# A change to a kernel

A Trainium2 kernel in raw Bass. Each change is traced through the code before it is run; then its result is given, and at the end why.

## The inputs

From the reference program:

~~~python
kernel_name = 'mk_vit_tower_d1_tok_img1024_r4_9b05f6'
~~~

The reference program's inputs, by name, type and shape:

~~~text
x: float32 [32, 3, 96, 96]
L0_tok_W: float32 [256, 768]
L0_tok_b: float32 [256]
L0_tok_cls_token: float32 [1, 1, 256]
L0_tok_pos_embedding: float32 [1, 37, 256]
L0_attn_Wq: float32 [256, 256]
L0_attn_bq: float32 [256]
L0_attn_Wk: float32 [256, 256]
L0_attn_bk: float32 [256]
L0_attn_Wv: float32 [256, 256]
L0_attn_bv: float32 [256]
L0_attn_Wo: float32 [256, 256]
L0_attn_bo: float32 [256]
L0_attn_gamma: float32 [256]
L0_attn_beta: float32 [256]
L0_ffn_switch_w: float32 [256, 8]
L0_ffn_switch_b: float32 [8]
L0_ffn_w1: float32 [8, 256, 1024]
L0_ffn_b1: float32 [8, 1024]
L0_ffn_w2: float32 [8, 1024, 256]
L0_ffn_b2: float32 [8, 256]
~~~

## The kernel

This version passes the check below. Parts that the changes do not touch are left out, as marked.

~~~python
import numpy as np
import concourse.bass as bass
from concourse import mybir
from contextlib import ExitStack
IMAGES, EMBED, PATCH, SIDE, CHANNELS = 32, 256, 16, 96, 3
GRID = SIDE // PATCH
TOKENS = GRID * GRID + 1
PIXELS = CHANNELS * PATCH * PATCH
PER = 3
GROUPS = -(-IMAGES // PER)
T = PER * TOKENS
ROWS = IMAGES * TOKENS
HEADS, HEAD = 16, 16
EXPERTS, HIDDEN = 8, 1024
P = 128
KP, KE, KH = PIXELS // P, EMBED // P, HIDDEN // P
STRIP, STRIPS = 32, 4
BLOCKS = (ROWS + (STRIP - 1) * EXPERTS) // STRIP
QUADS = -(-BLOCKS // STRIPS)
REGION = ROWS
# ... lines 21 to 26 stand in the diff
THRESH = 1
TABLE = {}
def _columns():
    at = 0
    for name, n in (("even", 1), ("odd", 1), ("trash_out", 1), ("descending", EXPERTS),
                    ("first_slot", EXPERTS), ("valid", GROUPS), ("trash_slot", GROUPS), ("token", GROUPS),
                    ("block", BLOCKS), ("block_row", BLOCKS), ("region_row", EXPERTS),
                    ("threshold", EXPERTS * THRESH), ("upto", EXPERTS * EXPERTS), ("expert", EXPERTS)):
# ... lines 35 to 38 left out
def vit_layer(nc, patches, w_embed, position, first_row, w_qk, b_qk, w_v, w_o, rows4, w_switch, b_switch,
              b1, b2, experts, table, identity, masks, no_ids, out):
    f32, bf16, i32 = mybir.dt.float32, mybir.dt.bfloat16, mybir.dt.int32
    ALU, ACT, AX = mybir.AluOpType, mybir.ActivationFunctionType, mybir.AxisListType
    SCALE = float(HEAD) ** -0.5
    ds = bass.ds
    ctx = ExitStack()
    with ctx:
        def sb(name, cols, dt=f32, parts=P):
            return ctx.enter_context(nc.sbuf_tensor(name, [parts, cols], dt))
        def sem(name):
            return ctx.enter_context(nc.semaphore(name))
        MASK_COLS = 4 * T + T + P + T
        ARENA = 6 * KE * HIDDEN + RING * PAY + 4 * HIDDEN + KE * P + 3 * EMBED
        W = sb("expert_weights", EXPERTS * 2 * KE * HIDDEN)
# ... lines 54 to 64 left out
        source_rows = sb("source_rows", QUADS, i32)
        live = sb("live", QUADS)
        arena = sb("arena", ARENA)
        class Places:
            def __init__(self):
                self.at = 0
            def take(self, cols):
                self.at += cols
                assert self.at <= ARENA, self.at
                return arena[:, self.at - cols:self.at]
        tokens_phase, experts_phase = Places(), Places()
        w1_strip = [None] + [experts_phase.take(KE * HIDDEN) for _ in range(STRIPS - 1)]
        w2_strip = [None] + [experts_phase.take(KE * HIDDEN) for _ in range(STRIPS - 1)]
        gathered_rows = [experts_phase.take(PAY) for _ in range(RING)]
# ... lines 79 to 87 left out
        first_row_sb = tokens_phase.take(EMBED)
        attention_weights = tokens_phase.take(KE * HIDDEN)
# ... lines 90 to 94 left out
        rows4_sb = tokens_phase.take(4 * EMBED)
        bv, bo, gamma, beta = (rows4_sb[0:T, i * EMBED:(i + 1) * EMBED] for i in range(4))
        w_switch_sb = sb("w_switch_sb", KE * EXPERTS)
        b_switch_sb = sb("b_switch_sb", EXPERTS)
        masks_sb = tokens_phase.take(MASK_COLS // 2).bitcast(bf16)
        causal, earlier = masks_sb[0:T, 0:4 * T], masks_sb[0:T, 4 * T:5 * T]
        ones_b, ident_b = masks_sb[0:T, 5 * T:5 * T + P], masks_sb[0:T, 5 * T + P:6 * T + P]
        token_rows = tokens_phase.take(KE * HIDDEN)
        hidden, attn, attn_g = (token_rows[:, i * EMBED:j * EMBED] for i, j in (
            (0, IN_FLIGHT), (IN_FLIGHT, IN_FLIGHT + 1), (IN_FLIGHT + 1, IN_FLIGHT + 2)))
        normed = tokens_phase.take(EMBED)
        normedT = tokens_phase.take(KE * T)
        qT = tokens_phase.take(KE * T)
        kT = tokens_phase.take(2 * KE * T)
        values = [tokens_phase.take(VALUES) for _ in range(2)]
        big = tokens_phase.take(2 * HEADS * T)
        probs, probsT = big[:, 0:HEADS * T], big[:, HEADS * T:2 * HEADS * T]
        sums = sb("sums", HEADS)
        inverse = sb("inverse", HEADS)
# ... lines 114 to 120 stand in the diff
        var_eps = sb("var_eps", 3)
        rstd = sb("rstd", 3)
        exponent = sb("exponent", 3)
        top = sb("top", HEADS)
        best = sb("best", 4)
        negated = sb("negated", EXPERTS)
        numer = sb("numer", EXPERTS)
        picks = sb("picks", EXPERTS)
        onehot = sb("onehot", EXPERTS, bf16)
        rank = sb("rank", EXPERTS)
# ... lines 131 to 139 stand in the diff
        scratch = hidden_rows
        b1_turned = payload[1][0:EXPERTS * KH, 0:P]
        of_experts = sb("of_experts", 5 * EXPERTS)
        needs_i = sb("needs_i", 2 * EXPERTS, i32)
        of_quads = sb("of_quads", 4 * QUADS)
# ... lines 145 to 155 left out
        p_b1 = bank[7][0:EXPERTS * KH, 0:P]
        def col(name, parts=P, at=None):
            a, b = TABLE[name]
            if at is None:
                return tab[0:parts, a:b]
            return tab[0:parts, ds(a + at, 1)]
        EMBED_PIECES = 3
        w_embed_loaded = [sem(f"w_embed_loaded_{i}") for i in range(EMBED_PIECES)]
        embed_loaded, qk_loaded, attn_loaded, ffn_loaded = (
            sem("embed_loaded"), sem("qk_loaded"), sem("attn_loaded"), sem("ffn_loaded"))
        second_patches_loaded = sem("second_patches_loaded")
        patches_loaded, embedded, hidden_made = sem("patches_loaded"), sem("embedded"), sem("hidden_made")
        dve_ready = sem("dve_ready")
        a_stats, a_moments = sem("a_stats"), sem("a_moments")
        rstd_made, normed_made = sem("rstd_made"), sem("normed_made")
        var_eps_made = sem("var_eps_made")
        normed_turned, normedT_made = sem("normed_turned"), sem("normedT_made")
        k_made, v_made, k_copied, v_copied = sem("k_made"), sem("v_made"), sem("k_copied"), sem("v_copied")
        scored, top_found, probs_made = sem("scored"), sem("top_found"), sem("probs_made")
        probs_turned, probsT_made = sem("probs_turned"), sem("probsT_made")
        inverted, inverse_made, inverse_turned, inverseT_made, weighed, weightedT_made = (
            sem("inverted"), sem("inverse_made"), sem("inverse_turned"), sem("inverseT_made"),
            sem("weighed"), sem("weightedT_made"))
        projected, attn_made, c_stats, c_moments, attn_g_made = (
            sem("projected"), sem("attn_made"), sem("c_stats"), sem("c_moments"), sem("attn_g_made"))
        beta_added, residual_made, d_stats, d_moments = (
            sem("beta_added"), sem("residual_made"), sem("d_stats"), sem("d_moments"))
        normed2_made, normed2_turned, normed2T_made = (
# ... lines 184 to 194 stand in the diff
        w1_copied = [None] + [sem(f"w1_copied_{s}") for s in range(1, STRIPS - 1)]
        w1_loaded = [sem(f"w1_loaded_{half}") for half in range(2)]
        w2_copied = [None] + [sem(f"w2_copied_{s}") for s in range(1, STRIPS)]
        ffn_out, ffn_read, target_diff, target_made, result_made = (
            sem("ffn_out"), sem("ffn_read"), sem("target_diff"), sem("target_made"), sem("result_made"))
        b1_loaded, b2_loaded = ([sem(f"{name}_{i}") for i in range(n)] for name, n in (("b1_loaded", 2), ("b2_loaded", RING)))
        b1_turn, b1_copied, b1_written = sem("b1_turn"), sem("b1_copied"), sem("b1_written")
        constants_made = sem("constants_made")
# ... lines 203 to 210 stand in the diff
        WEIGHT_LOADS = 16
        ROUTE_STEPS = 6
        SOURCE_READY, TABLE_READY = 15, 19
        START_PRODUCTS, WAIT_PRODUCTS, FETCH_PRODUCTS = 8, 6, 17
        LAST = GROUPS + 4
        FULL = GROUPS
        def hidden_of(g):
            return hidden[0:T, ds(g % IN_FLIGHT * EMBED, EMBED)]
# ... lines 219 to 221 left out
        def runs(t, stage):
            return not isinstance(t, int) or 0 <= t - stage < GROUPS
        def later(g, n=1):
            return not isinstance(g, int) or g >= n
        def steps(eng, step, finish):
            for t in range(FULL):
                step(t, t % 2)
            step(GROUPS, GROUPS % 2)
            finish()
        G = GROUPS - 1
        assert (GROUPS - FULL) % 2 == 0 and G % 2 == 0
        def up_to(count):
            return min(count, GROUPS) if isinstance(count, int) else count
        def turns(q, ring):
            return 16 * (q // ring) + 16
# ... lines 237 to 242 left out
        def w1_of(e):
            return W[:, ds(e * KE * HIDDEN, KE * HIDDEN)]
        def w2_of(e):
            return W[:, ds(W2_AT + e * KE * HIDDEN, KE * HIDDEN)]
        def expert(eng, strip, q):
            at = strip * QUADS + q
            return eng.value_load(expert_in[0:1, at:at + 1], min_val=0, max_val=EXPERTS - 1)
        block = ctx.enter_context(nc.Block(no_gpsimd_drain=True))
        @block.sync
        def _(sp):
            sp.dma_start(patch_sb, patches[0, :, :]).then_inc(patches_loaded, 16)
            for i in range(EMBED_PIECES):
                piece = slice(i * KP * EMBED // EMBED_PIECES, (i + 1) * KP * EMBED // EMBED_PIECES)
                sp.dma_start(w_embed_sb[:, piece], w_embed[:, piece]).then_inc(w_embed_loaded[i], 16)
            sp.dma_start(position_sb[0:T, :], position).then_inc(embed_loaded, 16)
            sp.dma_start(first_row_sb[0:T, :], first_row).then_inc(embed_loaded, 16)
            sp.dma_start(ident[:, :], identity).then_inc(embed_loaded, 16)
            sp.dma_start(second_patches, patches[1, :, :]).then_inc(second_patches_loaded, 16)
            for dst, src in ((w_qk_sb, w_qk), (b_qk_sb, b_qk), (tab, table)):
                sp.dma_start(dst[:, :], src).then_inc(qk_loaded, 16)
            sp.dma_start(big[0:T, 0:masks_sb.shape[1]], masks).then_inc(qk_loaded, 16)
# ... lines 264 to 270 stand in the diff
                    .then_inc(patches_loaded, 16)
            each = W.shape[1] // WEIGHT_LOADS
# ... lines 273 to 288 stand in the diff
                if t >= spread:
                    load_weights(early + t - spread)
                elif t >= 1:
                    for n in range(early * (t - 1) // (spread - 1), early * t // (spread - 1)):
                        load_weights(n)
# ... lines 294 to 310 stand in the diff
                    if q:
                        sp.wait_ge(ffn_hidden, halves(q - 1, half))
                    sp.dma_start(w1_half(w1_strip[3], half),
# ... lines 314 to 321 stand in the diff
        def _(pool):
            def settled():
                pool.sem_inc(pool_passed)
            def inverse_deviations(t):
                for stage, moments_sem in ((0, a_moments), (3, c_moments), (4, d_moments)):
                    if runs(t, stage):
                        pool.wait_ge(moments_sem, t - stage + 1)
                        settled()
                for stage, used_sem in ((1, normed_made), (4, residual_made), (5, normed2_made)):
                    if runs(t, stage):
                        pool.wait_ge(used_sem, t - stage + 1)
                        settled()
                variance = moments[0:T, :].rearrange("p (i c) -> p i c", c=2)[:, :, 1]
                nc.gpsimd.tensor_scalar(var_eps[0:T, :], variance, EPS, None, ALU.add).then_inc(var_eps_made, 1)
                pool.wait_ge(var_eps_made, t + 1)
                settled()
                nc.gpsimd.tensor_tensor(rstd[0:T, :], var_eps[0:T, :], exponent[0:T, :], ALU.pow).then_inc(rstd_made, 1)
            def add_beta(g):
                pool.wait_ge(normed_made, g + 1)
# ... lines 341 to 411 stand in the diff
                    pool.wait_ge(hidden_read, halves(q - 2, 1))
                    settled()
                nc.gpsimd.indirect_dma_start(b1_rows[q % 2], None, b1_dram[:, :],
                                             bass.IndirectOffsetOnAxis(expert_of[:, q:q + 1], 0)) \
                    .then_inc(b1_loaded[q % 2], 16)
            def fetch_b2(q):
                pool.wait_ge(x_turned, q + 1)
                settled()
                nc.gpsimd.indirect_dma_start(gathered_rows[q % RING][:, EMBED:2 * EMBED], None, b2_table,
                                             bass.IndirectOffsetOnAxis(expert_of[:, q:q + 1], 0)) \
                    .then_inc(b2_loaded[q % RING], 16)
            def store(q):
                if q:
                    pool.wait_ge(stored, 16 * q)
                    settled()
                pool.wait_ge(target_made, q + 1)
                settled()
                pool.wait_ge(result_made, q + 1)
# ... lines 430 to 457 stand in the diff
                    fetch_b2(q + 1)
            store(QUADS - 2)
            store(QUADS - 1)
            pool.wait_ge(stored, 16 * QUADS)
        @block.scalar
        def _(act):
            def copy_q_and_k(g):
                act.wait_ge(k_made, g + 1)
                if later(g):
                    act.wait_ge(scored, 2 * g)
                for c in range(KE):
# ... lines 469 to 471 left out
                    for parity, name in enumerate(("even", "odd")):
                        to = (2 * c + parity) * T
                        ins = nc.scalar.activation(kT[:, to:to + T], p_k[:, at], ACT.Identity,
                                                   bias=k_bias[:, KE * parity + c:KE * parity + c + 1],
                                                   scale=col(name))
                ins.then_inc(k_copied, 1)
            def copy_probsT(g):
                if later(g):
# ... lines 480 to 515 left out
            def route_numer(g):
# ... lines 517 to 519 left out
                nc.scalar.activation(numer[0:T, :], negated[0:T, :], ACT.Exp, bias=best[0:T, 0:1], scale=-1.0,
                                     accum_out=best[0:T, 2:3]).then_inc(numer_made, 1)
# ... lines 522 to 547 left out
                route_numer(G)
            steps(act, step, finish)
# ... lines 550 to 557 stand in the diff
                nc.scalar.activation(w1_half(w1_strip[2], half), w1_half(w1_of(e), half), ACT.Copy) \
                    .then_inc(w1_copied[2], 1)
# ... lines 560 to 581 left out
            for q in range(QUADS):
# ... lines 583 to 597 left out
        def _(pe):
            mm, turn = nc.tensor.matmul, nc.tensor.transpose
            def keep_clock(products, tile=ident):
                for _ in range(products):
                    mm(bank[6][:, 0:P], tile[:, 0:P], tile[:, 0:P], start=True, stop=True)
            def embed(g):
# ... lines 604 to 606 left out
                else:
                    pe.wait_ge(patches_loaded, 16 * g if later(g) else 16)
# ... lines 609 to 673 left out
            def weigh(g, place):
                pe.wait_ge(v_copied, g + 1)
                if later(g):
# ... lines 677 to 689 left out
            def project_out(g):
                pe.wait_ge(weightedT_made, g + 1)
                for k in range(KE):
# ... lines 693 to 705 stand in the diff
                pe.wait_ge(normed2T_made, g + 1)
                for k in range(KE):
                    ins = mm(route_banks[other][1], n2T_places[other][:, k * T:(k + 1) * T],
                             w_switch_sb[:, k * EXPERTS:(k + 1) * EXPERTS],
                             start=(k == 0), stop=(k == KE - 1))
                ins.then_inc(logits_made, 1)
            def count(g, other=0):
                pe.wait_ge(route_steps, ROUTE_STEPS * g + 5)
                mm(route_banks[other][2], earlier, onehot[0:T, :], start=True, stop=True)
                mm(route_banks[other][3], ones_b, onehot[0:T, :], start=True, stop=True).then_inc(ranked, 1)
            def step(t, place):
# ... lines 717 to 739 left out
                if early:
                    keep_clock(WAIT_PRODUCTS)
# ... lines 742 to 748 stand in the diff
                    turn_normed(t)
                    turn(p_b1, b1_sb[:, :], ident[:, :]).then_inc(b1_turn, 1)
# ... lines 751 to 754 left out
            def finish():
                count(G - 3)
# ... lines 757 to 769 stand in the diff
            pe.wait_ge(dve_ready, 1)
            keep_clock(START_PRODUCTS, values[0])
# ... lines 772 to 779 stand in the diff
            def turn_rows(q):
                pe.wait_ge(gathered[q % RING], turns(q, RING))
                if q:
                    pe.wait_ge(xT_made, q)
                rows = gathered_rows[q % RING]
# ... lines 785 to 787 left out
            def first_layer(e, q):
                pe.wait_ge(xT_made, q + 1)
                for half in range(2):
# ... lines 791 to 795 left out
                    for k in range(KE):
                        at = k * HIDDEN + half * HIDDEN // 2
                        for strip in range(STRIPS):
                            if strip == 0:
                                w1 = W[:, ds(e * KE * HIDDEN + at, HIDDEN // 2)]
# ... lines 801 to 849 left out
        def _(dve):
            v = nc.vector
            def settled():
                dve.sem_inc(dve_passed)
            def mean(i):
                return moments[0:T, 2 * i:2 * i + 1]
            def row_stats(i, rows, made, g, stats_sem):
                dve.wait_ge(made, g + 1)
                settled()
                v.bn_stats(stats[0:T, 6 * i:6 * i + 6], rows).then_inc(stats_sem, 1)
            def row_moments(i, g, stats_sem, moments_sem):
                dve.wait_ge(stats_sem, g + 1)
                settled()
                v.bn_aggr(moments[0:T, 2 * i:2 * i + 2], stats[0:T, 6 * i:6 * i + 6]).then_inc(moments_sem, 1)
            def embed_rows(g):
                dve.wait_ge(embedded, g + 1)
                if later(g, IN_FLIGHT):
                    dve.wait_ge(payload_copied, 2 * (g - IN_FLIGHT) + 2)
                v.tensor_tensor(hidden_of(g), p_h, position_sb[0:T, :], ALU.add) \
                    .then_inc(hidden_made, 1)
            def inverse_deviations(t):
                if runs(t, 3):
                    scale_attention(t - 3)
                if runs(t, 2) and t <= GROUPS:
                    widen_inverse(t - 2)
                dve.wait_ge(rstd_made, t + 1)
            def normalize(g):
                if later(g):
# ... lines 878 to 887 stand in the diff
                dve.wait_ge(attn_g_made, g + 1)
                h = hidden_of(g)
                v.scalar_tensor_tensor(h, attn_g[0:T, :], rstd[0:T, 1:2], h, ALU.mult, ALU.add) \
                    .then_inc(residual_made, 1)
            def find_top(g, half):
                if half == 0 and later(g):
# ... lines 894 to 899 left out
            def copy_values(g, place):
                dve.wait_ge(v_made, g + 1)
                v.tensor_tensor(values[place][0:T, :].rearrange("p (h d) -> p h d", h=HEADS)[:, :, 0:HEAD],
                                p_v.rearrange("p (h d) -> p h d", h=HEADS),
                                bv.rearrange("p (h d) -> p h d", h=HEADS), ALU.add).then_inc(v_copied, 1)
            def invert(g):
                dve.wait_ge(probs_made, 4 * g + 4)
                if later(g):
                    dve.wait_ge(inverse_made, g)
                v.reciprocal(inverse[0:T, :], sums[0:T, :]).then_inc(inverted, 1)
            def widen_inverse(g):
                dve.wait_ge(inverted, g + 1)
                if later(g):
# ... lines 913 to 915 left out
            def divide(g):
                dve.wait_ge(inverseT_made, g + 1)
                if later(g):
                    dve.wait_ge(projected, g)
                v.tensor_tensor(weightedT[:, :], p_oT, inverseT[:, :], ALU.mult).then_inc(weightedT_made, 1)
            def attention_rows(g):
                dve.wait_ge(projected, g + 1)
                v.tensor_tensor(attn[0:T, :], p_y, bo, ALU.add).then_inc(attn_made, 1)
            def scale_attention(g):
                dve.wait_ge(c_moments, g + 1)
                v.scalar_tensor_tensor(attn_g[0:T, :], attn[0:T, :], mean(1), gamma, ALU.subtract, ALU.mult) \
                    .then_inc(attn_g_made, 1)
            def pick(g, other=0):
                n = ROUTE_STEPS * g
                dve.wait_ge(logits_made, g + 1)
                if later(g):
                    dve.wait_ge(numer_made, g)
                v.scalar_tensor_tensor(negated[0:T, :], route_banks[other][1], -1.0, b_switch_sb[0:T, :],
                                       ALU.mult, ALU.subtract).then_inc(route_steps, 1)
                dve.wait_ge(route_steps, n + 1)
                v.tensor_reduce(best[0:T, 0:1], negated[0:T, :], AX.X, ALU.min).then_inc(route_steps, 1)
                dve.wait_ge(route_steps, n + 2)
                v.scalar_tensor_tensor(picks[0:T, :], negated[0:T, :], best[0:T, 0:1], col("descending", T),
                                       ALU.is_equal, ALU.mult).then_inc(route_steps, 1)
                dve.wait_ge(route_steps, n + 3)
                v.tensor_reduce(best[0:T, 1:2], picks[0:T, :], AX.X, ALU.max).then_inc(route_steps, 1)
                dve.wait_ge(route_steps, n + 4)
                if later(g):
# ... lines 944 to 952 stand in the diff
                    dve.wait_ge(own_rank, 4 * g)
                v.tensor_tensor(rank[0:T, :], route_banks[other][2], next_slot[0:T, :], ALU.add) \
                    .then_inc(own_rank, 1)
# ... lines 956 to 975 stand in the diff
            def d_row_moments(g):
                row_stats(2, hidden_of(g), residual_made, g, d_stats)
                row_moments(2, g, d_stats, d_moments)
            def step(t, place):
                if runs(t, 0):
# ... lines 981 to 991 stand in the diff
                    v.tensor_copy(masks_sb[0:T, :], big[0:T, 0:masks_sb.shape[1]]).then_inc(dve_ready, 1)
                    v.tensor_scalar(q_bias[:, :], b_qk_sb[:, 0:KE], SCALE, None, ALU.mult).then_inc(dve_ready, 1)
                    for parity, name in enumerate(("even", "odd")):
                        v.tensor_scalar(k_bias[:, KE * parity:KE * (parity + 1)], b_qk_sb[:, KE:2 * KE],
                                        col(name), None, ALU.mult).then_inc(dve_ready, 1)
                inverse_deviations(t)
# ... lines 998 to 1004 stand in the diff
                    copy_values(t - 1, place)
# ... lines 1006 to 1027 left out
            def place_constants():
                v.tensor_scalar(strip_i[:, :], col("trash_out"), -float(ROWS), None, ALU.add) \
                    .then_inc(constants_made, 1)
                dve.wait_ge(constants_made, 1)
                v.tensor_scalar(strip_i[:, :], strip_i[:, :], 5, None, ALU.logical_shift_right) \
                    .then_inc(constants_made, 1)
                dve.wait_ge(constants_made, 2)
                v.tensor_copy(strip_f[:, :], strip_i[:, :]).then_inc(constants_made, 1)
                dve.wait_ge(constants_made, 3)
                v.tensor_scalar(block_of[:, :], col("block").rearrange("p (q s) -> p q s", s=STRIPS)[:, :, 0],
# ... lines 1038 to 1044 stand in the diff
            v.memset(values[1][:, :], 0.0).then_inc(dve_ready, 1)
            dve.wait_ge(dve_ready, 2)
            dve.wait_ge(embed_loaded, 16 * EMBED_LOADS)
            v.tensor_tensor(position_sb[0:T, :], position_sb[0:T, :], first_row_sb[0:T, :], ALU.add) \
# ... lines 1049 to 1083 stand in the diff
                n[0] += 1
                ins.then_inc(tables_steps, 1)
# ... lines 1086 to 1094 left out
            E, Q, B = EXPERTS, QUADS, BLOCKS
# ... lines 1096 to 1104 left out
            dve.wait_ge(own_rank, 4 * GROUPS)
            dve.wait_ge(constants_made, 5)
            link(v.tensor_scalar(padded, next_slot[:, :], float(STRIP - 1), None, ALU.add))
            link(v.tensor_scalar(shifted, padded, 5, None, ALU.logical_shift_right))
            link(v.scalar_tensor_tensor(needs, col("first_slot"), -1.0 / STRIP, shifted, ALU.mult, ALU.add))
# ... lines 1110 to 1147 left out
            def add_b1(q, half):
                if half == 0:
                    dve.wait_ge(b1_loaded[q % 2], turns(q, 2))
# ... lines 1151 to 1154 left out
                v.tensor_tensor(hidden_rows[:, at], p_hidden[half][:, :], b1_rows[q % 2][:, at], ALU.add) \
                    .then_inc(hidden_read, 1)
            def aim(q):
                dve.wait_ge(gathered[q % RING], turns(q, RING))
# ... lines 1159 to 1162 left out
                v.scalar_tensor_tensor(target_f[:, :], gathered_rows[q % RING][:, PAY - 1:PAY], col("trash_out"),
                                       live[:, q:q + 1], ALU.subtract, ALU.mult).then_inc(target_diff, 1)
                dve.wait_ge(target_diff, q + 1)
                v.tensor_tensor(target[:, q % 2:q % 2 + 1], target_f[:, :], col("trash_out"), ALU.add) \
                    .then_inc(target_made, 1)
            def combine(q):
                r = q % RING
                rows = gathered_rows[r]
                dve.wait_ge(ffn_out, halves(q, 1))
                dve.wait_ge(b2_loaded[r], turns(q, RING))
                if q:
                    dve.wait_ge(result_made, q)
                v.tensor_tensor(ffn_sum, p_ffn[q % 2][:, 0:EMBED], rows[:, EMBED:2 * EMBED], ALU.add) \
                    .then_inc(ffn_read, 1)
                dve.wait_ge(ffn_read, q + 1)
# ... lines 1178 to 1185 stand in the diff
            copy_w1(e1, 0, 1)
            copy_w2(e1, e3, 0, 0)
            copy_w2(e1, e3, 0, 1)
            for q in range(QUADS):
# ... lines 1190 to 1194 left out
                if q + 1 < QUADS:
# ... lines 1196 to 1198 left out
                if q + 1 < QUADS:
# ... lines 1200 to 1203 left out
            copy_w2(before1, before3, QUADS - 1, 1)
            combine(QUADS - 2)
            aim(QUADS - 1)
            combine(QUADS - 1)
def _constants():
# ... lines 1209 to 1220 left out
    token = T * np.arange(GROUPS)[None, :] + row[:, None]
# ... lines 1222 to 1233 left out
    return tab, np.eye(P, dtype=np.float32), masks
# ... lines 1235 to 1276 left out
~~~

## The check

Each version is built for the chip and then run in the instruction-level simulator with its race detector on. The run must end, and the outputs must be finite and agree with the reference within bounds. A version can fail by a data race, a semaphore race, a deadlock, NaN or inf, wrong values, a read of memory that it has not written, or a refusal by the build. The simulator fills memory that was never written with NaN and refuses most reads of bytes that still belong to an earlier tile. The race detector takes semaphore waits and drains, with what follows from them, as order. Queue order serves between TensorE's matmuls and transposes, except in the row-tile case below; on another engine it does not order a compute instruction's write after an earlier compute instruction's read, whatever the distance. It also counts as data races, when nothing orders them, two engines on one PSUM bank and 32-partition quadrant, reads included; two matmuls from different row tiles of one tiling mode into one bank and quadrant; and two Pool instructions in which different Q7 cores both read or both write the same 16 partitions, the cores being counted from each operand's start partition. A wait on an engine's compute instruction covers its earlier compute instructions. Most reads of SBUF or PSUM bytes last written under another tensor's name are refused, padding included.

## Change 1, to the kernel above

~~~diff
--- before.py
+++ after.py
@@ -21,6 +21,7 @@
 PAY = 2 * EMBED + 2
 RING = 4
 IN_FLIGHT = 6
+PAYLOADS = 3
 VALUES = 2 * HEADS * HEAD
 EPS = 1e-5
 MASKED = -1e30
@@ -114,7 +115,7 @@
         inverse_wide = tokens_phase.take(EMBED)
         inverseT = tokens_phase.take(KE * T)
         weightedT = tokens_phase.take(KE * T)
-        payload = [tokens_phase.take(PAY) for _ in range(2)]
+        payload = [tokens_phase.take(PAY) for _ in range(PAYLOADS)]
         normed2T = tokens_phase.take(KE * T)
         stats = sb("stats", 18)
         moments = sb("moments", 6)
@@ -131,9 +132,7 @@
         rank_own = sb("rank_own", EXPERTS)
         next_slot = sb("next_slot", EXPERTS)
         slot_f = sb("slot_f", 1)
-        slot = sb("slot", 2, i32)
-        token_ids = sb("token_ids", GROUPS, i32)
-        token_of = sb("token_of", RING, i32)
+        slot = sb("slot", PAYLOADS, i32)
         target_f = sb("target_f", 1)
         unused = sb("unused", 1)
         target = sb("target", 2, i32)
@@ -184,11 +183,10 @@
             sem("normed2_made"), sem("normed2_turned"), sem("normed2T_made"))
         logits_made, route_steps, numer_made = sem("logits_made"), sem("route_steps"), sem("numer_made")
         ranked, payload_copied = sem("ranked"), sem("payload_copied")
-        ids_cleared = sem("ids_cleared")
-        ids_scattered, rows_written = ([sem(f"{name}_{i}") for i in range(2)] for name in ("ids_scattered", "rows_written"))
+        row_cleared = sem("row_cleared")
+        rows_scattered = [sem(f"rows_scattered_{i}") for i in range(PAYLOADS)]
         tables_steps = sem("tables_steps")
-        ids_gathered, gathered = (
-            [sem(f"{name}_{r}") for r in range(RING)] for name in ("ids_gathered", "gathered"))
+        gathered = [sem(f"gathered_{r}") for r in range(RING)]
         stored = sem("stored")
         x_turned, xT_made, ffn_hidden, hidden_read, hT_turned, gelu_made = (
             sem("x_turned"), sem("xT_made"), sem("ffn_hidden"), sem("hidden_read"), sem("hT_turned"), sem("gelu_made"))
@@ -203,8 +201,7 @@
         prob_made = sem("prob_made")
         sp_passed, pool_passed, dve_passed = sem("sp_passed"), sem("pool_passed"), sem("dve_passed")
         own_rank = sem("own_rank")
-        rows_dram = nc.dram_tensor("rows_dram", (GROUPS * T, PAY), f32).ap()
-        ids_dram = nc.dram_tensor("ids_dram", (EXPERTS * REGION + P, 1), i32).ap()
+        rows_dram = nc.dram_tensor("rows_dram", (EXPERTS * REGION + P, PAY), f32).ap()
         b1_dram = nc.dram_tensor("b1_dram", (EXPERTS, HIDDEN), f32).ap()
         b2_table = b2.rearrange("p (e n) -> (p e) n", n=EMBED)
         EMBED_LOADS, QK_LOADS, ATTN_LOADS = 3, 4, 6
@@ -264,7 +261,9 @@
             for dst, src in ((w_v_sb, w_v), (rows4_sb, rows4), (w_o_sb, w_o), (w_switch_sb, w_switch),
                              (b_switch_sb, b_switch), (b1_sb, b1)):
                 sp.dma_start(dst[:, :], src).then_inc(attn_loaded, 16)
-            sp.dma_start(ids_dram, no_ids).then_inc(ids_cleared, 16)
+            unowned = (EXPERTS - 1) * REGION - 1
+            sp.dma_start(rows_dram[unowned:unowned + 1, :], no_ids[0:PAY, :].rearrange("n a -> a n").bitcast(f32)) \
+                .then_inc(row_cleared, 16)
             def load_patches(g):
                 sp.wait_ge(embedded, g)
                 sp.dma_start(patch_sb, patches[ds(g, 1), :, :].rearrange("a p n -> (a p) n")) \
@@ -273,16 +272,6 @@
             early, spread = WEIGHT_LOADS - (GROUPS - 5), 5
             def load_weights(n):
                 sp.dma_start(W[:, ds(n * each, each)], experts[:, ds(n * each, each)]).then_inc(ffn_loaded, 16)
-            def write_rows(g, place):
-                sp.wait_ge(payload_copied, 2 * g + 2)
-                sp.sem_inc(sp_passed)
-                sp.wait_ge(prob_made, g + 1)
-                sp.sem_inc(sp_passed)
-                sp.wait_ge(normed2_made, g + 1)
-                if g >= 2:
-                    sp.sem_inc(sp_passed)
-                    sp.wait_ge(rows_written[place], 16 * (g // 2))
-                sp.dma_start(rows_dram[ds(g * T, T), :], payload[place][0:T, :]).then_inc(rows_written[place], 16)
             def step(t, place):
                 if runs(t + 1, 0) and not (isinstance(t, int) and t == 0):
                     load_patches(t + 1)
@@ -294,17 +283,11 @@
                 if t == 3:
                     sp.wait_ge(b1_copied, 1)
                     sp.dma_start(b1_dram.rearrange("e (f n) -> (e f) n", n=P), b1_turned).then_inc(b1_written, 16)
-                if runs(t, 5):
-                    write_rows(t - 5, 1 - place)
             for t in range(GROUPS - 2):
                 step(t, t % 2)
             for n in range(WEIGHT_LOADS - 2, WEIGHT_LOADS):
                 load_weights(n)
-            for t in range(GROUPS - 2, LAST):
-                if runs(t + 1, 0):
-                    load_patches(t + 1)
-                write_rows(t - 5, (t - 5) % 2)
-            write_rows(G, G % 2)
+            load_patches(G)
             def load_w1(q):
                 e = expert(sp, 3, q)
                 for half in range(2):
@@ -314,8 +297,6 @@
                                  w1_half(experts[:, ds(e * KE * HIDDEN, KE * HIDDEN)], half)) \
                         .then_inc(w1_loaded[half], 16)
             sp.wait_ge(tables_steps, TABLE_READY)
-            sp.wait_ge(rows_written[0], 16 * (GROUPS // 2 + 1))
-            sp.wait_ge(rows_written[1], 16 * (GROUPS // 2))
             for q in range(QUADS):
                 load_w1(q)
         @block.gpsimd
@@ -341,71 +322,63 @@
                 settled()
                 h = hidden_of(g)
                 nc.gpsimd.tensor_tensor(h, h, beta, ALU.add).then_inc(beta_added, 1)
-            def fill_payload(g, place):
-                if later(g, 2):
-                    pool.wait_ge(rows_written[place], 16 * (g // 2))
+            def fill_payload(g):
+                if g >= PAYLOADS:
+                    pool.wait_ge(rows_scattered[g % PAYLOADS], 16 * (g // PAYLOADS))
                     settled()
                 elif g == 1:
                     pool.wait_ge(b1_written, 16)
                     settled()
                 pool.wait_ge(d_stats, g + 1)
                 settled()
-                nc.gpsimd.tensor_copy(payload[place][0:T, 0:EMBED], hidden_of(g)).then_inc(payload_copied, 1)
-                nc.gpsimd.tensor_copy(payload[place][0:T, PAY - 1:PAY], col("token", T, g)) \
+                nc.gpsimd.tensor_copy(payload[g % PAYLOADS][0:T, 0:EMBED], hidden_of(g)).then_inc(payload_copied, 1)
+                nc.gpsimd.tensor_copy(payload[g % PAYLOADS][0:T, PAY - 1:PAY], col("token", T, g)) \
                     .then_inc(payload_copied, 1)
-            def scatter_ids(g, place):
-                if g >= 2:
-                    pool.wait_ge(ids_scattered[place], 16 * (g // 2))
-                    settled()
+            def scatter_rows(g):
+                i = g % PAYLOADS
+                pool.wait_ge(payload_copied, 2 * g + 2)
+                settled()
+                pool.wait_ge(normed2_made, g + 1)
+                settled()
+                pool.wait_ge(prob_made, g + 1)
+                settled()
                 pool.wait_ge(route_steps, ROUTE_STEPS * g + ROUTE_STEPS)
                 settled()
-                slots = bass.IndirectOffsetOnAxis(slot[0:T, place:place + 1], 0)
-                nc.gpsimd.indirect_dma_start(ids_dram[:, :], slots, token_ids[0:T, g:g + 1], None) \
-                    .then_inc(ids_scattered[place], 16)
+                nc.gpsimd.indirect_dma_start(rows_dram[:, :], bass.IndirectOffsetOnAxis(slot[0:T, i:i + 1], 0),
+                                             payload[i][0:T, :], None).then_inc(rows_scattered[i], 16)
             def step(t, place):
                 inverse_deviations(t)
                 if t == 1:
                     pool.wait_ge(qk_loaded, 16 * QK_LOADS)
                     pool.wait_ge(attn_loaded, 16 * ATTN_LOADS)
                 if t == 4:
-                    pool.wait_ge(ids_cleared, 16)
-                    pool.wait_ge(constants_made, 6)
+                    pool.wait_ge(row_cleared, 16)
                 if runs(t, 1):
                     add_beta(t - 1)
                 if runs(t, 4):
-                    fill_payload(t - 4, place)
+                    fill_payload(t - 4)
                 if runs(t, 5):
-                    scatter_ids(t - 5, 1 - place)
+                    scatter_rows(t - 5)
             def finish():
                 inverse_deviations(GROUPS + 1)
-                scatter_ids(G - 3, 1)
-                fill_payload(G - 2, 0)
-                fill_payload(G - 1, 1)
+                scatter_rows(G - 3)
+                fill_payload(G - 2)
+                fill_payload(G - 1)
                 inverse_deviations(GROUPS + 2)
-                scatter_ids(G - 2, 0)
+                scatter_rows(G - 2)
                 inverse_deviations(GROUPS + 3)
-                fill_payload(G, 0)
-                scatter_ids(G - 1, 1)
-                scatter_ids(G, 0)
+                fill_payload(G)
+                scatter_rows(G - 1)
+                scatter_rows(G)
             pool.wait_ge(dve_ready, 2)
             steps(pool, step, finish)
-            def find(q):
-                r = q % RING
-                if q >= RING:
-                    pool.wait_ge(gathered[r], turns(q - RING, RING))
-                    settled()
-                nc.gpsimd.indirect_dma_start(token_of[:, r:r + 1], None, ids_dram[:, :],
-                                             bass.IndirectOffsetOnAxis(source_rows[:, q:q + 1], 0)) \
-                    .then_inc(ids_gathered[r], 16)
             def fetch(q):
                 r = q % RING
                 if q >= RING:
                     pool.wait_ge(result_made, q - RING + 1)
                     settled()
-                pool.wait_ge(ids_gathered[r], turns(q, RING))
-                settled()
                 nc.gpsimd.indirect_dma_start(gathered_rows[r], None, rows_dram[:, :],
-                                             bass.IndirectOffsetOnAxis(token_of[:, r:r + 1], 0)) \
+                                             bass.IndirectOffsetOnAxis(source_rows[:, q:q + 1], 0)) \
                     .then_inc(gathered[r], 16)
             def fetch_b1(q):
                 if q >= 2:
@@ -430,28 +403,21 @@
                 settled()
                 nc.gpsimd.indirect_dma_start(out[:, :], bass.IndirectOffsetOnAxis(target[:, q % 2:q % 2 + 1], 0),
                                              result[q % 2], None).then_inc(stored, 16)
-            pool.wait_ge(ids_scattered[0], 16 * (GROUPS // 2 + 1))
-            pool.wait_ge(ids_scattered[1], 16 * (GROUPS // 2))
             pool.wait_ge(tables_steps, SOURCE_READY)
-            find(0)
-            find(1)
-            pool.wait_ge(rows_written[0], 16 * (GROUPS // 2 + 1))
-            pool.wait_ge(rows_written[1], 16 * (GROUPS // 2))
+            for i in range(PAYLOADS):
+                pool.wait_ge(rows_scattered[i], 16 * len(range(i, GROUPS, PAYLOADS)))
+            fetch(0)
             pool.wait_ge(b1_written, 16)
-            fetch(0)
             pool.wait_ge(tables_steps, TABLE_READY)
             fetch_b1(0)
             fetch(1)
             fetch_b1(1)
-            find(2)
             fetch_b2(0)
             for q in range(QUADS):
                 if q >= 2:
                     store(q - 2)
                 if q + 2 < QUADS:
                     fetch(q + 2)
-                if q + 3 < QUADS:
-                    find(q + 3)
                 if q + 2 < QUADS:
                     fetch_b1(q + 2)
                 if q + 1 < QUADS:
@@ -550,8 +516,6 @@
             act.wait_ge(attn_loaded, 16 * ATTN_LOADS)
             nc.scalar.activation(unused[:, :], b1_sb[:, 0:1], ACT.Gelu_apprx_tanh)
             act.wait_ge(tables_steps, TABLE_READY)
-            act.wait_ge(rows_written[0], 16 * (GROUPS // 2 + 1))
-            act.wait_ge(rows_written[1], 16 * (GROUPS // 2))
             def copy_w1(e, q, half):
                 if q:
                     act.wait_ge(ffn_hidden, halves(q - 1, half))
@@ -693,13 +657,13 @@
                     ins = mm(p_y, weightedT[:, k * T:(k + 1) * T], w_o_sb[:, k * EMBED:(k + 1) * EMBED],
                              start=(k == 0), stop=(k == KE - 1))
                 ins.then_inc(projected, 1)
-            def turn_normed2(g, place, counted, other=0):
+            def turn_normed2(g, counted, other=0):
                 pe.wait_ge(normed2_made, g + 1)
                 if later(counted):
                     pe.wait_ge(own_rank, 4 * counted)
                 for c in range(KE):
                     ins = turn(route_banks[other][0][:, c * T:(c + 1) * T],
-                               payload[place][0:T, EMBED + c * P:EMBED + (c + 1) * P],
+                               payload[g % PAYLOADS][0:T, EMBED + c * P:EMBED + (c + 1) * P],
                                ident[0:T, 0:T])
                 ins.then_inc(normed2_turned, 1)
             def route(g, other=0):
@@ -742,7 +706,7 @@
                 if runs(t, 0) and not early:
                     turn_normed(t)
                 if runs(t, 4):
-                    turn_normed2(t - 4, place, t - 4)
+                    turn_normed2(t - 4, t - 4)
                 if runs(t, 1):
                     score(t - 1)
                 if early:
@@ -757,13 +721,13 @@
                 turn_probs(G)
                 weigh(G, (G + 1) % 2)
                 turn_inverse(G)
-                turn_normed2(G - 2, 0, G - 2)
+                turn_normed2(G - 2, G - 2)
                 route(G - 2, 0)
                 project_out(G)
                 count(G - 2, 0)
-                turn_normed2(G - 1, 1, 0, other=1)
+                turn_normed2(G - 1, 0, other=1)
                 route(G - 1, 1)
-                turn_normed2(G, 0, G - 1)
+                turn_normed2(G, G - 1)
                 count(G - 1, 1)
                 route(G, 0)
                 count(G, 0)
@@ -772,8 +736,6 @@
             steps(pe, step, finish)
             pe.wait_ge(ffn_loaded, 16 * WEIGHT_LOADS)
             pe.wait_ge(tables_steps, TABLE_READY)
-            keep_clock(FETCH_PRODUCTS)
-            pe.wait_ge(ids_gathered[0], 16)
             keep_clock(FETCH_PRODUCTS)
             def rows_of(strip):
                 return slice(strip * STRIP, (strip + 1) * STRIP)
@@ -878,10 +840,10 @@
                     dve.wait_ge(normed_turned, g)
                 v.tensor_scalar(normed[0:T, :], hidden_of(g), mean(0), rstd[0:T, 0:1],
                                 ALU.subtract, ALU.mult).then_inc(normed_made, 1)
-            def normalize2(g, place):
-                if later(g, 2):
-                    dve.wait_ge(rows_written[place], 16 * (g // 2))
-                v.tensor_scalar(payload[place][0:T, EMBED:2 * EMBED], hidden_of(g), mean(2),
+            def normalize2(g):
+                if g >= PAYLOADS:
+                    dve.wait_ge(rows_scattered[g % PAYLOADS], 16 * (g // PAYLOADS))
+                v.tensor_scalar(payload[g % PAYLOADS][0:T, EMBED:2 * EMBED], hidden_of(g), mean(2),
                                 rstd[0:T, 2:3], ALU.subtract, ALU.mult).then_inc(normed2_made, 1)
             def add_residual(g):
                 dve.wait_ge(beta_added, g + 1)
@@ -944,9 +906,9 @@
                     dve.wait_ge(ranked, g)
                 v.tensor_scalar(onehot[0:T, :], picks[0:T, :], best[0:T, 1:2], col("valid", T, g),
                                 ALU.is_equal, ALU.mult).then_inc(route_steps, 1)
-            def top_prob(g, place):
+            def top_prob(g):
                 dve.wait_ge(numer_made, g + 1)
-                v.reciprocal(payload[place][0:T, 2 * EMBED:2 * EMBED + 1], best[0:T, 2:3]).then_inc(prob_made, 1)
+                v.reciprocal(payload[g % PAYLOADS][0:T, 2 * EMBED:2 * EMBED + 1], best[0:T, 2:3]).then_inc(prob_made, 1)
             def rank_rows(g, other=0):
                 dve.wait_ge(ranked, g + 1)
                 if later(g):
@@ -956,20 +918,21 @@
             def keep_own_rank(g):
                 dve.wait_ge(own_rank, 4 * g + 1)
                 v.tensor_tensor(rank_own[0:T, :], rank[0:T, :], onehot[0:T, :], ALU.mult).then_inc(own_rank, 1)
-            def set_slots(g, place, other=0):
+            def set_slots(g, other=0):
                 dve.wait_ge(own_rank, 4 * g + 2)
                 v.tensor_reduce(slot_f[0:T, :], rank_own[0:T, :], AX.X, ALU.add).then_inc(own_rank, 1)
                 v.tensor_tensor(next_slot[:, :], route_banks[other][3], next_slot[:, :], ALU.add) \
                     .then_inc(own_rank, 1)
                 dve.wait_ge(own_rank, 4 * g + 3)
-                if later(g, 2):
-                    dve.wait_ge(ids_scattered[place], 16 * (g // 2))
-                v.tensor_tensor(slot[0:T, place:place + 1], slot_f[0:T, :], col("trash_slot", T, g), ALU.add) \
+                i = g % PAYLOADS
+                if g >= PAYLOADS:
+                    dve.wait_ge(rows_scattered[i], 16 * (g // PAYLOADS))
+                v.tensor_tensor(slot[0:T, i:i + 1], slot_f[0:T, :], col("trash_slot", T, g), ALU.add) \
                     .then_inc(route_steps, 1)
-            def place_rows(g, place, other=0):
+            def place_rows(g, other=0):
                 rank_rows(g, other)
                 keep_own_rank(g)
-                set_slots(g, place, other)
+                set_slots(g, other)
             def a_row_moments(g):
                 row_stats(0, hidden_of(g), hidden_made, g, a_stats)
                 row_moments(0, g, a_stats, a_moments)
@@ -981,11 +944,11 @@
                     embed_rows(t)
                     a_row_moments(t)
                 if runs(t, 5):
-                    place_rows(t - 5, 1 - place)
+                    place_rows(t - 5)
                 if runs(t, 2):
                     invert(t - 2)
                 if runs(t, 5):
-                    top_prob(t - 5, 1 - place)
+                    top_prob(t - 5)
                 if isinstance(t, int) and t == 1:
                     dve.wait_ge(qk_loaded, 16 * QK_LOADS)
                     v.tensor_copy(next_slot[:, :], col("first_slot")).then_inc(dve_ready, 1)
@@ -998,7 +961,7 @@
                 if runs(t, 0):
                     normalize(t)
                 if runs(t, 4):
-                    normalize2(t - 4, place)
+                    normalize2(t - 4)
                 if runs(t, 1):
                     if isinstance(t, int) and t == 1:
                         dve.wait_ge(attn_loaded, 16 * ATTN_LOADS)
@@ -1038,7 +1001,6 @@
                                 strip_f[:, :], None, ALU.add).then_inc(constants_made, 1)
                 v.scalar_tensor_tensor(region_of[:, :], strip_f[:, :].broadcast_to([P, EXPERTS]), -float(STRIP),
                                        col("region_row"), ALU.mult, ALU.add).then_inc(constants_made, 1)
-                v.tensor_copy(token_ids[:, :], col("token")).then_inc(constants_made, 1)
             v.memset(values[0][:, :], 0.0).then_inc(dve_ready, 1)
             v.memset(moments[:, :], 1.0)
             v.memset(exponent[:, :], -0.5)
@@ -1049,35 +1011,35 @@
                 .then_inc(dve_ready, 1)
             dve.wait_ge(dve_ready, 3)
             def finish():
-                top_prob(G - 3, 1)
-                place_rows(G - 3, 1)
+                top_prob(G - 3)
+                place_rows(G - 3)
                 invert(G)
                 widen_inverse(G)
                 inverse_deviations(GROUPS + 1)
-                normalize2(G - 2, 0)
+                normalize2(G - 2)
                 divide(G)
                 add_residual(G - 1)
                 d_row_moments(G - 1)
                 pick(G - 2, 0)
                 attention_rows(G)
-                top_prob(G - 2, 0)
+                top_prob(G - 2)
                 rank_rows(G - 2)
                 row_stats(1, attn[0:T, :], attn_made, G, c_stats)
                 keep_own_rank(G - 2)
                 row_moments(1, G, c_stats, c_moments)
-                set_slots(G - 2, 0)
+                set_slots(G - 2)
                 inverse_deviations(GROUPS + 2)
                 add_residual(G)
-                normalize2(G - 1, 1)
+                normalize2(G - 1)
                 d_row_moments(G)
                 inverse_deviations(GROUPS + 3)
-                normalize2(G, 0)
+                normalize2(G)
                 pick(G - 1, 1)
-                top_prob(G - 1, 1)
-                place_rows(G - 1, 1, 1)
+                top_prob(G - 1)
+                place_rows(G - 1, 1)
                 pick(G, 0)
-                top_prob(G, 0)
-                place_rows(G, 0, 0)
+                top_prob(G)
+                place_rows(G, 0)
             steps(dve, step, finish)
             n = [0]
             def made(ins):
@@ -1178,8 +1140,6 @@
                 v.scalar_tensor_tensor(result[q % 2], ffn_sum, rows[:, PAY - 2:PAY - 1], rows[:, 0:EMBED],
                                        ALU.mult, ALU.add).then_inc(result_made, 1)
             dve.wait_ge(ffn_loaded, 16 * WEIGHT_LOADS)
-            dve.wait_ge(rows_written[0], 16 * (GROUPS // 2 + 1))
-            dve.wait_ge(rows_written[1], 16 * (GROUPS // 2))
             dve.wait_ge(tables_steps, TABLE_READY + 1)
             e1, e3 = expert(dve, 1, 0), expert(dve, 3, 0)
             copy_w1(e1, 0, 0)
~~~

### Trace

1. Hunks in order.
   - `PAYLOADS = 3` is added. `payload` grows from two to three places of 514 columns, and `normed2T` moves up by 514.
   - `slot` gets 3 columns. `token_ids` and `token_of` go.
   - Semaphores `row_cleared` and `rows_scattered[0..2]` replace `ids_*` and `rows_written`.
   - `rows_dram` becomes (9600, 514), and `ids_dram` goes.
   - SP clears one row instead of all ids, and its `write_rows` goes.
   - Pool: `fill_payload` uses `g % 3`, `scatter_rows` replaces `scatter_ids`, `find` goes, and `fetch` gathers by `source_rows`.
   - ACT, SP and DVE lose their `rows_written` waits before the expert phase.
   - PE: `turn_normed2` uses `g % 3`, and one idle product run goes.
   - DVE: `normalize2`, `top_prob` and `set_slots` use `g % 3`. The sixth `constants_made` increment goes.

2. Numbers. GROUPS = 11, T = 111, G = 10, ROWS = REGION = 1184, BLOCKS = 44, QUADS = 11. Rows in `rows_dram`: 8*1184+128 = 9600. `unowned` = 7*1184-1 = 8287, in bounds.

3. Clearing DMA. `no_ids[0:514,:]` rearranged is [1, 514] of int32 viewed as f32, matching [1, 514]. The old values served as gather indices into 1221 rows, so they are small non-negative integers and their bits are finite tiny floats. Pool waits `row_cleared` 16 at t == 4, before the first scatter at t == 5. The clear is therefore ordered before every scatter and gather.

4. Semaphore counts.
   - Scatter g uses i = g % 3. At g = 3, `fill_payload` waits `rows_scattered[0]` for 16*1 (scatter 0).
   - At g = 5 it waits `[2]` for 16 (scatter 2). At g = 10 it waits `[1]` for 48 (scatters 1, 4, 7).
   - Final waits: i=0 has 0,3,6,9 = 64; i=1 has 1,4,7,10 = 64; i=2 has 2,5,8 = 48. `len(range(i, 11, 3))` gives 4, 4, 3.
   - Can two DMAs on one semaphore be in flight? Scatter g is issued after `fill_payload(g)` on the same Pool queue, and that waited for the full count of g-3. This meets the Trainium skill's DMA rule that only the full 16 proves landing and that in-flight transfers must not share a count.

5. Contents of a payload place. Columns 0:256 and 513 come from Pool, with `payload_copied` 2g+2. Columns 256:512 come from DVE, with `normed2_made`. Column 512 is the reciprocal, with `prob_made`. `scatter_rows` waits on all three and on `route_steps` 6g+6 for the slots. All 514 columns have a writer and a wait.

6. Reuse of a place. `normalize2(3)` waits for scatter 0. `top_prob(3)` has no wait of its own, but DVE passed that wait earlier, before `normalize2(3)`. PE's read in `turn_normed2(0)` precedes logits, routing and `route_steps` 6, which scatter 0 waited for. `b1_turned` lies in `payload[1]` columns 0:128, and g == 1 keeps `b1_written`. DVE writes columns 256:512 there, which are disjoint. `payload[2]` starts at g = 2.

7. Slots. `set_slots(g)` waits for scatter g-3 before rewriting `slot[:, i]`. At g = 2 column 2 is new. Its increment feeds scatter g, so the wait cannot be met by scatter g itself.

8. Deadlock. At t, Pool runs `inverse_deviations(t)` first, then fill t-4 and scatter t-5. DVE emits `place_rows(t-5)` and `top_prob(t-5)` before it waits for `rstd_made` t+1, so scatter t-5 is served. In the tail, `normalize2(9)` needs scatter 6, issued at t = 11. `normalize2(10)` needs scatter 7, issued in `finish` after the deviations of 12. Scatter 8 needs `set_slots(8)`, which DVE issues before its deviations of 13. No cycle appears.

9. Concurrent scatters. Scatters g and g+1 may overlap in time. Ranks are distinct within a region, and regions are 1184 rows apart. The `trash_slot` values for invalid rows are not printed, but they already had to fit the 128 spare rows. Row uniqueness is unchanged, so the writes are disjoint.

10. SP tail. The loop t = 0..8 loads patches 2..9 and `load_patches(G)` loads 10. Eleven groups are covered.

11. Constants. Removing the `token_ids` copy leaves five increments. DVE waits for 5 and Pool's wait for 6 is gone. That closes.

12. Gather order. `fetch(0)` follows `tables_steps` 15 and all three full scatter counts. The ring wait `result_made` q-3 is unchanged. `b1_written` still precedes `fetch_b1(0)`.

13. Overlay on the arena. Without the removed waits, can ACT, SP or DVE write payload bytes still being scattered? The strips occupy columns 0 to 12288. The printed takes before `payload` sum to 12193, and the hidden takes (embedding weights of 1536, patches and others) come on top, which puts `payload` beyond 12288. Strip copies are clear of it.

14. After the strips and `gathered_rows`, the rest of the expert phase starts at 14344. `b1_rows` is loaded by Pool after the scatter waits, and `xT` and the hidden values follow `gathered` or `b1_loaded`. One exception remains: `scratch = hidden_rows` is written while the tables are built, with no wait for scatter 8 of `payload[2]`. Whether the new 514 columns reach it depends on takes at lines 79 to 94, which are left out. The printed lines show no overlap.

15. Space. ARENA is 12288+2056+4096+256+768 = 19464. The printed token takes now total 13957, so 5507 columns remain for the hidden ones. The known hidden needs, 1536 for embedding, about 1332 for patches and 256 for position, fit.

16. Unwritten rows. Ids were cleared everywhere before, but now only row 8287 is. Does a padding row of a strip read an unwritten row? `live[:, q]` is kept per partition and forces such rows to `trash_out`. The lines that form `source_rows` are left out. The cleared single row fits a table that directs non-live rows to it. If instead they kept their own slot, NaN would be read. The printed lines do not settle it.

17. Weighing. Counts, order and reuse close. The riskiest new access is the gather from `rows_dram` by `source_rows`, covered by `row_cleared` and the three full `rows_scattered` waits. The remaining doubts are an unwritten padding row and `scratch` over `payload[2]`, and neither is shown. The forecast is a pass with moderate confidence.

Verdict before the run: it passes the check (chance of passing: 60 in 100).

### Result

The version failed with a data race.

~~~text
RaceCondition: Single-core race (core 0)
WRITE(arena) without proper synchronization with prior op READ(arena) which is Pool instruction #76, but this WRITE is only synchronized with Pool instructions through #75.
Prior Instruction I-747 :  PL TensorCopy out=[dt.float32@arena_set+15165:[[19464, 111], [1, 256]]] in=[dt.float32@arena_set+7207:[[19464, 111], [1, 256]]]  update:S[payload_copied]++1
Current Instruction I-6034 : DVE TensorCopy out=[dt.float32@arena_set+7168:[[19464, 128], [1, 1024]]] in=[dt.float32@expert_weights_set:R[DVE_tmp_6039][[32768, 128], [1, 1024]]]  update:S[w2_copied_1]++1
~~~

## Trying a fix

The message's write is I-6034, the DVE copy that increments `w2_copied_1`, over arena columns 7168 to 8191. The earlier read is I-747, Pool #76, over 7207 to 7462. Summing takes back from its output at 15165 puts `payload[1]` there and `hidden` at 6183, so 7207 is slot 4 and the copy is `fill_payload(10)`. DVE knows Pool only through the `pow` behind `rstd_made` 14, issued just before it. The tables need routing, not this copy, so `TABLE_READY` does not cover it. Removing DVE's `rows_written` waits, which followed `payload_copied`, set the race off; step 13 checked payload bytes, not `hidden`. DVE must wait for all 22 `payload_copied` increments. That wait names the read itself and lets scatters finish meanwhile. SP's `w1_strip[3]` ends at 6144 and ACT's `w2_strip[2]` starts at 8192, clear of `hidden`.

~~~diff
--- before.py
+++ after.py
@@ -1142,4 +1142,5 @@
             dve.wait_ge(ffn_loaded, 16 * WEIGHT_LOADS)
             dve.wait_ge(tables_steps, TABLE_READY + 1)
+            dve.wait_ge(payload_copied, 2 * GROUPS)
             e1, e3 = expert(dve, 1, 0), expert(dve, 3, 0)
             copy_w1(e1, 0, 0)
~~~

Pool makes two `payload_copied` increments for each of 11 groups, so 22 is the final count and orders every `hidden` read before the strip copies. `fill_payload(10)` needs only `d_stats` 11 and scatter 7, both produced before this wait, so no cycle arises. No space changes. Later writes over `payload` follow Pool's full scatter waits. The remaining risk is an unwritten padding row in `rows_dram`, which this race could have hidden. Chance of passing: 72 in 100.

The patched version passed the check.

The run confirms that DVE lacked an order on Pool's last copies; the patched version was not run on a chip. One wait cures this and keeps row scattering. "`rstd_made` 14" is wrong: `inverse_deviations(GROUPS + 3)` makes it 15. "orders every `hidden` read" is too wide: the wait orders Pool's reads, while DVE's own read in `normalize2(10)` is ordered through `normed2_made` 11, on which PE waits, and `logits_made` 11, on which DVE waits. That ACT writes `w2_strip[2]`, and that all later writes over `payload` follow the scatter waits, rests on left-out lines; `scratch` may be an exception.

## Why change 1 failed

The deciding rule is that a write needs an order after the earlier read on another engine, not merely on an instruction just before that read. The check states that a wait on an engine's compute instruction covers its earlier compute instructions; it does not cover a later one.

Before the change, `sp.wait_ge(payload_copied, 2 * g + 2)` in `write_rows` and DVE's waits for `rows_written` formed the chain. The Trainium skill's architecture page calls unsynchronised concurrent access a real hazard, so a chip gives no guarantee either.

The trace in hindsight. Step 13 went wrong. It asked whether engines can "write payload bytes still being scattered" and closed with "Strip copies are clear of it". That holds for `payload`, but `hidden_of(g)`, the source of the copy that fills it, was never tested, although the removed wait covered it too.

The printed takes already showed the danger. At least 3725 columns precede `token_rows`, and at most 5507 columns of takes are not printed, so it starts between 3725 and 9232. Place 4 then starts between 4749 and 10256, always inside the 12288 strip columns.

Step 15 rightly concludes that its needs fit, but its three figures, 1536 + 1332 + 256 = 3124, cannot all be takes before the payload, since 14651 - 12193 leaves 2458. The message's addresses showed this only afterwards.

Step 17 repeats the error of step 13 when it says that order and reuse close.

The doubts of steps 14 and 16, `scratch` over `payload[2]` and unwritten rows, rest on left-out lines. The patched version touches neither, and the check raised neither.

To carry over. When a change removes a wait on a transfer before an arena is reused, list everything that wait implied, including the source reads of the copies that filled the transferred buffer, and compare each range with the new writes.
